# A change to a kernel

A Trainium2 kernel in Tile for eight cores. Each change is traced through the code before it is run; then its result is given, and at the end why.

## The inputs

From the reference program:

~~~python
kernel_name = 'mk_pixart_seq_d1_seqx_r4_5fe24f'
~~~

The reference program's inputs, by name, type and shape, before any split over the cores:

~~~text
x: bfloat16 [16, 256, 256]
cond_1024: bfloat16 [16, 256]
ctx_1024: bfloat16 [16, 256, 256]
L0_xcond_W_mod: bfloat16 [256, 1536]
L0_xcond_b_mod: bfloat16 [1536]
L0_xcond_W_qkv: bfloat16 [256, 768]
L0_xcond_b_qkv: bfloat16 [768]
L0_xcond_W_proj: bfloat16 [256, 256]
L0_xcond_b_proj: bfloat16 [256]
L0_xcond_W_qc: bfloat16 [256, 256]
L0_xcond_b_qc: bfloat16 [256]
L0_xcond_W_kvc: bfloat16 [256, 512]
L0_xcond_b_kvc: bfloat16 [512]
L0_xcond_W_cproj: bfloat16 [256, 256]
L0_xcond_b_cproj: bfloat16 [256]
L0_xcond_W_mlp1: bfloat16 [256, 1024]
L0_xcond_b_mlp1: bfloat16 [1024]
L0_xcond_W_mlp2: bfloat16 [1024, 256]
L0_xcond_b_mlp2: bfloat16 [256]
~~~

## The kernel

This version passes the check below.

~~~python
from concourse import bass, mybir
from concourse.libnrt import PhysicalAddress
from concourse.masks import make_identity
from concourse.replica_groups import get_dma_mask_from_physical, logical_to_physical_core_id
ACT = mybir.ActivationFunctionType
ALU = mybir.AluOpType
AX = mybir.AxisListType
BF = mybir.dt.bfloat16
F32 = mybir.dt.float32
I32 = mybir.dt.int32
EPS = 1e-6
SAFE = 65536.0
W8 = ("core_a", "core_b", "hbm")
def input_shard_spec():
    return {
        "x": (W8, None, None),
        "cond_1024": (W8, None),
        "ctx_1024": (W8, None, None),
    }
def kernel(tc, ins, outs):
    nc = tc.nc
    out = outs[0]
    g = lambda n: ins["L0_xcond_" + n]
    with (
        tc.sbuf_pool(name="w", bufs=1) as wp,
        tc.psum_pool(name="ps", bufs=2) as pS,
        tc.psum_pool(name="pv", bufs=1) as pV,
        tc.psum_pool(name="pa", bufs=1) as pA,
        tc.psum_pool(name="pb", bufs=1) as pB,
        tc.psum_pool(name="pn", bufs=1) as pN,
    ):
        sb = lambda shape, dt, name: wp.tile(shape, dt, name=name)
        pC = [pA, pB]
        bank = lambda name, pool: pool.tile([128, 2, 256], F32, name=name, tag="M")
        bankb = lambda name, pool: pool.tile([128, 2, 512], BF, name=name, tag="M")
        big = lambda name: pS.tile([128, 2, 2, 256], F32, name=name, tag="S")
        xt = [sb([128, 2, 256], BF, f"x{b}") for b in range(2)]
        ct = [sb([128, 2, 256], BF, f"c{b}") for b in range(2)]
        rowsC = sb([4, 128], BF, "rowsC")
        rowsM = sb([128, 128], BF, "rowsM")
        sel = sb([128, 12, 2], BF, "sel")
        nc.vector.memset(rowsM[:], 0.0)
        nc.vector.memset(rowsM[32:33, :], 1.0)
        nc.vector.memset(sel[:], 0.0)
        nc.vector.memset(sel[32:33, 2:4, :], 1.0)
        nc.vector.memset(sel[32:33, 8:10, :], 1.0)
        rowsA = sb([6, 128], BF, "rowsA")
        rowsB = sb([6, 128], BF, "rowsB")
        brow = sb([128, 3, 256], BF, "brow")
        bgate = sb([128, 2, 256], BF, "bgate")
        wmod = sb([128, 2, 1536], BF, "wmod")
        wqkv = sb([128, 2, 768], BF, "wqkv")
        wproj = sb([128, 2, 256], BF, "wproj")
        wqc = sb([128, 2, 256], BF, "wqc")
        wkvc = sb([128, 2, 512], BF, "wkvc")
        wcproj = sb([128, 2, 256], BF, "wcproj")
        wm1 = sb([128, 2, 1024], BF, "wm1")
        wm2 = sb([128, 8, 256], BF, "wm2")
        kc = lambda w: w.rearrange("(k p) n -> p k n", p=128)
        tok = lambda t, b: t[b].rearrange("(p j) d -> p j d", j=2)
        vec = lambda v: v.rearrange("(c p) -> c p", p=128)
        row = lambda v, lo: v[lo:lo + 256].unsqueeze(0)
        with tc.block(schedule_with_timeline_sim=True):
            nc.sync.dma_start(out=xt[0][:], in_=tok(ins["x"], 0))
            nc.scalar.dma_start(out=rowsC[:], in_=ins["cond_1024"].rearrange("b (k p) -> (b k) p", p=128))
            nc.scalar.preload_act_table_set("natural_log_exp_and_others")
            dma = nc.sync.dma_start
            dma(out=wmod[:, :, 0:512], in_=kc(g("W_mod"))[:, :, 0:512])
            dma(out=rowsM[0:12, :], in_=vec(g("b_mod")))
            dma(out=wqkv[:], in_=kc(g("W_qkv")))
            dma(out=rowsA[:], in_=vec(g("b_qkv")))
            dma(out=xt[1][:], in_=tok(ins["x"], 1))
            dma(out=wmod[:, :, 512:768], in_=kc(g("W_mod"))[:, :, 512:768])
            dma(out=wproj[:], in_=kc(g("W_proj")))
            dma(out=ct[0][:], in_=tok(ins["ctx_1024"], 0))
            dma(out=wkvc[:], in_=kc(g("W_kvc")))
            dma(out=rowsB[0:2, :], in_=vec(g("b_qc")))
            dma(out=rowsB[2:6, :], in_=vec(g("b_kvc")))
            dma(out=wqc[:], in_=kc(g("W_qc")))
            dma(out=ct[1][:], in_=tok(ins["ctx_1024"], 1))
            dma(out=wcproj[:], in_=kc(g("W_cproj")))
            dma(out=wmod[:, :, 768:1536], in_=kc(g("W_mod"))[:, :, 768:1536])
            dma(out=wm2[:], in_=kc(g("W_mlp2")))
            dma(out=wm1[:], in_=kc(g("W_mlp1")))
            ident = sb([128, 128], BF, "ident")
            make_identity(nc, ident[:])
            nc.gpsimd.tensor_copy(sel[0:12, :, :], ident[0:12, 0:12].unsqueeze(2).to_broadcast([12, 12, 2]))
            bm1 = sb([128, 512], BF, "bm1")
            ones2 = sb([128, 2, 256], BF, "ones2")
            nc.gpsimd.memset(bgate[:], 0.0)
            nc.gpsimd.memset(bm1[:], 0.0)
            nc.gpsimd.tensor_copy(ones2[:], ident[:, 0:2].unsqueeze(2).to_broadcast([128, 2, 256]))
            nc.gpsimd.memset(brow[:], 0.0)
            for i in range(2):
                dma(out=bgate[0:1, i, :], in_=row(g("b_mod"), 512 + 768 * i))
            dma(out=bm1[0:2, :].rearrange("e (i p) -> e i p", p=128), in_=g("b_mlp1").rearrange("(i e p) -> e i p", e=2, p=128))
            for i, nm in enumerate(("b_proj", "b_cproj", "b_mlp2")):
                dma(out=brow[0:1, i, :], in_=row(g(nm), 0))
            ones = sb([128, 128], BF, "ones")
            nc.vector.memset(ones[:], 1.0)
            mhalf = sb([128, 2], F32, "mhalf")
            nc.gpsimd.memset(mhalf[:], -0.5)
            epsb = sb([128, 1], F32, "epsb")
            nc.vector.memset(epsb[:], EPS)
            vaug = {}
            for a in "sc":
                for b in range(2):
                    vaug[a, b] = sb([128, 2, 16, 17], BF, f"vaug{a}{b}")
                    nc.gpsimd.memset(vaug[a, b][:, :, :, 16:17], 1.0)
            blk8b = sb([128, 8], BF, "blk8b")
            blk8 = sb([128, 8], F32, "blk8")
            with nc.allow_low_precision("sums of 0/1 entries"):
                nc.vector.tensor_reduce(blk8b[:], ident[:].rearrange("p (h s) -> p h s", s=16), axis=AX.X, op=ALU.add)
            nc.vector.tensor_copy(blk8[:], blk8b[:])
            prod = sb([128, 4], F32, "prod")
            blkf = sb([128, 128], BF, "blkf")
            nc.vector.tensor_copy(blkf[:].rearrange("p (h s) -> p h s", s=16), blk8b[:].unsqueeze(2).to_broadcast([128, 8, 16]))
            def stats(src, name, on_pool, into=None):
                st = sb([128, 2, 6], F32, name + "st")
                mv, rs = into or (sb([128, 2, 2], F32, name + "mv"), sb([128, 2], F32, name + "rs"))
                for j in range(2):
                    nc.vector.bn_stats(st[:, j, :], src[:, j, :])
                for j in range(2):
                    nc.vector.bn_aggr(mv[:, j, :], st[:, j, :])
                if on_pool:
                    ve = sb([128, 2], F32, name + "ve")
                    nc.vector.tensor_scalar(ve[:], mv[:, :, 1], EPS, None, ALU.add)
                    nc.gpsimd.tensor_tensor(rs[:], ve[:], mhalf[:], ALU.pow)
                else:
                    lv = sb([128, 2], F32, name + "lv")
                    nc.scalar.activation(lv[:], mv[:, :, 1], ACT.Ln, bias=epsb[:])
                    nc.scalar.activation(rs[:], lv[:], ACT.Exp, scale=-0.5)
                return mv, rs
            def norm_T(src, name, xT, on_pool, eng, mod_b=None, on_act_T=False, pool=None, evac_act=False, split=False, known=None):
                mv, rs = known or stats(src, name, on_pool)
                if split:
                    yield
                xn = sb([128, 2, 256], BF, name + "xn")
                for j in range(2):
                    eng.tensor_scalar(xn[:, j, :], src[:, j, :], mv[:, j, 0:1], rs[:, j:j + 1], ALU.subtract, ALU.mult)
                yield
                tp = bankb(name + "tp", pool)
                tpv = tp[:, 0, :].rearrange("p (c t) -> p c t", c=2)
                tp2 = bankb(name + "tq", pN) if on_act_T else None
                for c in range(2):
                    for j in range(2):
                        dst = tp2[:, 0, j * 128:(j + 1) * 128] if on_act_T and c else tpv[:, c, j * 128:(j + 1) * 128]
                        nc.tensor.transpose(dst, xn[:, j, c * 128:(c + 1) * 128], ident[:])
                if mod_b is None:
                    copy(xT[:], tpv, evac_act)
                else:
                    i0, b = mod_b
                    for c in range(2):
                        if on_act_T and c:
                            nc.scalar.activation(xT[:, c, :], tp2[:, 0, 0:256], ACT.Identity, scale=mod[:, i0 + 2 + c, b:b + 1], bias=mod[:, i0 + c, b:b + 1])
                        else:
                            nc.vector.tensor_scalar(xT[:, c, :], tpv[:, c, :], mod[:, i0 + 2 + c, b:b + 1], mod[:, i0 + c, b:b + 1], ALU.mult, ALU.add)
                yield
            def chan_mm(ps, w, lo, xT):
                for k in range(2):
                    nc.tensor.matmul(ps, lhsT=w[:, k, lo:lo + 128], rhs=xT[:, k, :], start=k == 0, stop=k == 1)
            def tok_mm(ps, w, lo, xT, j, nk=2):
                for k in range(nk):
                    nc.tensor.matmul(ps, lhsT=xT[:, k, j * 128:(j + 1) * 128], rhs=w[:, k, lo:lo + 256], start=k == 0, stop=k == nk - 1)
            def tok_mm2(ps, w, xT, bias):
                nk = xT.shape[1]
                nc.tensor.matmul(ps[:], lhsT=ones[:], rhs=bias.unsqueeze(1).to_broadcast([128, 2, 256]), start=True, stop=False)
                for k in range(nk):
                    for j in range(2):
                        mm = nc.tensor.matmul(ps[:, j, :], lhsT=xT[:, k, j * 128:(j + 1) * 128], rhs=w[:, k, :], start=False, stop=k == nk - 1 and j == 1)
                return mm
            def copy(dst, src, on_act):
                if on_act:
                    nc.scalar.copy(dst, src)
                else:
                    nc.vector.tensor_copy(dst, src)
            def make_q(w, lo, xT, bcol, q, n, b):
                ps = [bank(f"{n}qp", pC[b]), bank(f"{n}qq", pC[1 - b])]
                for m in range(2):
                    chan_mm(ps[m][:, 0, :], w, lo + m * 128, xT)
                nc.vector.tensor_scalar(q[:, 0, :], ps[0][:, 0, :], bcol(0), None, ALU.add)
                nc.scalar.activation(q[:, 1, :], ps[1][:, 0, :], ACT.Identity, bias=bcol(1))
                yield
            def make_k(w, lo, xT, k, n, on_act, pool=None):
                ps = bank(f"{n}kp", pool)
                for m in range(2):
                    chan_mm(ps[:, m, :], w, lo + m * 128, xT)
                copy(k[:], ps[:], on_act)
                yield
            def make_v(w, lo, xT, va, n, on_act, pool=None):
                ps = bank(f"{n}vp", pool)
                for j in range(2):
                    tok_mm(ps[:, j, :], w, lo, xT, j)
                copy(va[:, :, :, 0:16], ps[:].rearrange("p j (h d) -> p j h d", d=16), on_act)
                yield
            def head_max(sq, mx, n, pool):
                ps = bank(n + "np", pool)
                for i in range(4):
                    c, tt = i // 2, i % 2
                    nc.tensor.matmul(ps[:, 0, i * 8:i * 8 + 8], lhsT=sq[:, c, tt * 128:(tt + 1) * 128], rhs=blk8b[:], start=True, stop=True)
                nc.vector.tensor_reduce(mx, ps[:, 0, 0:32], axis=AX.X, op=ALU.max)
                yield
            def sq_max(t, mx, n, eng, pool):
                sq = sb([128, 2, 256], BF, n + "sq")
                eng.tensor_tensor(sq[:], t[:], t[:], ALU.mult)
                yield
                yield from head_max(sq, mx, n, pool)
            def guard(n, ai, mx, k, ks, pool):
                ps = bank(n + "pr", pool)
                for i in (1, 0):
                    nc.tensor.matmul(ps[:, 0, i * 128:(i + 1) * 128], lhsT=mx[:, i:i + 1].to_broadcast([128, 128]), rhs=ident[:], start=True, stop=True)
                m2 = sb([128, 2], F32, n + "m2")
                rec = sb([128, 1], F32, n + "rec")
                nc.vector.tensor_reduce(m2[:], ps[:, 0, :].rearrange("p (i k) -> p i k", i=2), axis=AX.X, op=ALU.max)
                nc.vector.tensor_scalar(prod[:, ai:ai + 1], m2[:, 0:1], m2[:, 1:2], SAFE, ALU.mult, ALU.max)
                nc.vector.reciprocal(rec[:], prod[:, ai:ai + 1])
                last["ks", ai] = nc.vector.tensor_scalar(ks[:], k[:], rec[:], SAFE, ALU.mult, ALU.mult)
                yield
            last = {}
            def mask_q(qm, q, how):
                for h in range(8):
                    o = qm[:, :, h, :]
                    if how[h] == "d":
                        r = slice(16 * h, 16 * h + 16)
                        nc.sync.dma_start(out=qm[r, :, h, :], in_=q[r, :, :])
                    elif how[h] == "a":
                        nc.scalar.activation(o, q[:], ACT.Copy, scale=blk8[:, h:h + 1])
                    else:
                        eng = nc.vector if how[h] == "v" else nc.gpsimd
                        eng.tensor_scalar(o, q[:], blk8[:, h:h + 1], None, ALU.mult)
                yield
            def q_bound():
                ps = bank("gram", pN)
                for c in range(2):
                    sl_ = slice(c * 128, (c + 1) * 128)
                    for k in range(2):
                        nc.tensor.matmul(ps[:, c, 0:128], lhsT=wqc[:, k, sl_], rhs=wqc[:, k, sl_], start=k == 0, stop=k == 1)
                ab = sb([128, 2, 128], BF, "gabs")
                nc.scalar.activation(ab[:], ps[:, :, 0:128], ACT.Abs)
                bsq = sb([128, 2], BF, "bsq")
                nc.vector.tensor_tensor(bsq[:], colsB[:, 0:2], colsB[:, 0:2], ALU.mult)
                yield
                pr = bank("gsum", pN)
                for c in range(2):
                    nc.tensor.matmul(pr[:, 0, c * 8:c * 8 + 8], lhsT=ab[:, c, :], rhs=blk8b[:], start=True, stop=True)
                nc.tensor.matmul(pr[:, 1, 0:2], lhsT=blkf[:], rhs=bsq[:], start=True, stop=True)
                sel = sb([128, 2, 8], F32, "gsel")
                rsum = sb([128, 2], F32, "grs")
                nc.vector.tensor_tensor(sel[:], pr[:, 0, 0:16].rearrange("p (c h) -> p c h", c=2), blk8[:].unsqueeze(1).to_broadcast([128, 2, 8]), ALU.mult)
                nc.vector.tensor_reduce(rsum[:], sel[:], axis=AX.X, op=ALU.add)
                nc.vector.tensor_scalar(rsum[:], rsum[:], 1.15 * 256 * 1.02, None, ALU.mult)
                bs = sb([128, 2], F32, "gbs")
                nc.vector.tensor_scalar(bs[:], pr[:, 1, 0:2], 7.667 * 1.02, None, ALU.mult)
                nc.vector.tensor_tensor(rsum[:], rsum[:], bs[:], ALU.add)
                for b in range(2):
                    nc.vector.tensor_tensor(T["cmx", b][:, 0:1], rsum[:, 0:1], rsum[:, 1:2], ALU.max)
                yield
            colsA = sb([128, 6], F32, "colsA")
            colsB = sb([128, 6], F32, "colsB")
            sl = sb([128, 2, 2], BF, "sl")
            mod = sb([128, 8, 2], F32, "mod")
            cA = lambda i: colsA[:, i:i + 1]
            cB = lambda i: colsB[:, i:i + 1]
            def mod_cols(i0, src0, name, pool):
                ps = bank(name, pool)
                pv = ps[:, 0, 0:8]
                for i in range(4):
                    o = pv[:, 2 * i:2 * i + 2]
                    for k in range(2):
                        nc.tensor.matmul(o, lhsT=wmod[:, k, (src0 + i) * 128:(src0 + i + 1) * 128], rhs=sl[:, :, k], start=k == 0, stop=False)
                    nc.tensor.matmul(o, lhsT=rowsM[:], rhs=sel[:, src0 + i, :], start=False, stop=True)
                last["mod", i0] = nc.vector.tensor_copy(mod[:, i0:i0 + 4, :], pv.rearrange("p (i b) -> p i b", b=2))
            def cond_path():
                pc = bankb("cc_ps", pA)
                nc.tensor.transpose(pc[:, 0, 0:4], rowsC[:], ident[0:4, 0:4])
                cc = sb([128, 4], F32, "cc")
                cl = sb([128, 4], F32, "cl")
                ce = sb([128, 4], F32, "ce")
                nc.vector.tensor_scalar(cl[:], pc[:, 0, 0:4], -80.0, None, ALU.max)
                nc.scalar.activation(ce[:], cl[:], ACT.Exp, scale=-1.0)
                nc.vector.tensor_copy(cc[:], pc[:, 0, 0:4])
                nc.vector.tensor_scalar(ce[:], ce[:], 1.0, None, ALU.add)
                nc.vector.reciprocal(ce[:], ce[:])
                nc.vector.tensor_tensor(sl[:].rearrange("p b k -> p (b k)"), ce[:], cc[:], ALU.mult)
                mod_cols(0, 0, "modA", pB)
                ps = bankb("colsA_ps", pN)
                nc.tensor.transpose(ps[:, 0, 0:6], rowsA[:], ident[0:6, 0:6])
                nc.scalar.copy(colsA[:], ps[:, 0, 0:6])
            def colsB_path():
                pb = bankb("colsB_ps", pN)
                ps = pb[:, 0, :]
                nc.tensor.transpose(ps[:, 0:6], rowsB[:], ident[0:6, 0:6])
                nc.vector.tensor_copy(colsB[:], ps[:, 0:6])
                yield
            sbc = sb([128, 2, 2, 128], BF, "sbc")
            def sbc_path():
                nc.gpsimd.tensor_copy(sbc[:], sl[:].unsqueeze(3).to_broadcast([128, 2, 2, 128]))
                yield
            wpg = [sb([128, 2, 256], BF, f"wpg{b}") for b in range(2)]
            wm2g = [sb([128, 8, 256], BF, f"wm2g{b}") for b in range(2)]
            bpg = [sb([128, 256], BF, f"bpg{b}") for b in range(2)]
            bm2g = [sb([128, 256], BF, f"bm2g{b}") for b in range(2)]
            def gate(b, lo, bi, w, wg, nk, bi2, bg_row, n):
                pb = bank(n, pN)
                ps = pb[:, 0, :]
                for k in range(2):
                    nc.tensor.matmul(ps, lhsT=sbc[:, b, k, :], rhs=wmod[:, k, lo:lo + 256], start=k == 0, stop=False)
                nc.tensor.matmul(ps, lhsT=ones[:], rhs=bgate[:, bi, :], start=False, stop=True)
                gt = sb([128, 256], BF, n + "s")
                nc.scalar.copy(gt[:], ps)
                with tc.high_priority(offset=-4000 if nk == 8 else 0):
                    for k in range(nk):
                        nc.gpsimd.tensor_tensor(wg[:, k, :], w[:, k, :], gt[:], ALU.mult)
                nc.gpsimd.tensor_tensor(bg_row[:], brow[:, bi2, :], gt[:], ALU.mult)
                yield
            def chain(*gens):
                for x in gens:
                    yield from x
            def weave(*gens):
                gens = list(gens)
                while gens:
                    for x in list(gens):
                        if next(x, "end") == "end":
                            gens.remove(x)
                        else:
                            yield
            def low(gen):
                while True:
                    with tc.high_priority(offset=-1500):
                        if next(gen, "end") == "end":
                            return
                    yield
            def drain(x):
                for _ in x:
                    pass
            T = {}
            for b in range(2):
                for nm in ("sx", "tx", "ux", "vx", "sq", "sk", "cq", "ck", "so", "co", "sot", "cot", "sks", "cks"):
                    T[nm, b] = sb([128, 2, 256], BF, f"{nm}{b}")
                for nm in ("sqm", "cqm"):
                    T[nm, b] = sb([128, 2, 8, 256], BF, f"{nm}{b}")
                for nm in ("smx", "cmx"):
                    T[nm, b] = sb([128, 2], BF, f"{nm}{b}")
                for nm in ("x1", "x2"):
                    T[nm, b] = sb([128, 2, 256], F32, f"{nm}{b}")
            def self_prep_0():
                n, q, k = "s0", T["sq", 0], T["sk", 0]
                yield from norm_T(xt[0], n, T["sx", 0], False, nc.vector, (0, 0), True, pA)
                pq = bank(f"{n}qp", pB)
                pk = bank(f"{n}kp", pA)
                for m in range(2):
                    chan_mm(pq[:, m, :], wqkv, m * 128, T["sx", 0])
                for m in range(2):
                    chan_mm(pk[:, m, :], wqkv, 256 + m * 128, T["sx", 0])
                qsq = sb([128, 2, 256], BF, n + "qsq")
                ksq = sb([128, 2, 256], BF, n + "ksq")
                for m in range(2):
                    nc.vector.tensor_scalar(q[:, m, :], pq[:, m, :], cA(m), None, ALU.add)
                nc.scalar.activation(ksq[:], pk[:], ACT.Square)
                nc.scalar.copy(k[:], pk[:])
                nc.vector.tensor_tensor(qsq[:], q[:], q[:], ALU.mult)
                drain(head_max(ksq, T["smx", 0][:, 1:2], n + "nk", pB))
                drain(head_max(qsq, T["smx", 0][:, 0:1], n + "nq", pN))
                drain(guard(n, 0, T["smx", 0], k, T["sks", 0], pA))
                drain(mask_q(T["sqm", 0], q, "vvvvaadd"))
                drain(make_v(wqkv, 512, T["sx", 0], vaug["s", 0], n, True, pA))
            def self_prep_1():
                b, n = 1, "s1"
                q, k = T["sq", b], T["sk", b]
                g0 = norm_T(xt[b], n, T["sx", b], True, nc.vector, (0, b), False, pB, split=True)
                with tc.issue_after(last["mod", 0].ins):
                    next(g0)
                with tc.issue_after(last["ks", 0].ins):
                    next(g0)
                    drain(g0)
                pq = bank(f"{n}qp", pB)
                pk = bank(f"{n}kp", pA)
                for m in range(2):
                    chan_mm(pq[:, m, :], wqkv, m * 128, T["sx", b])
                for m in range(2):
                    chan_mm(pk[:, m, :], wqkv, 256 + m * 128, T["sx", b])
                for m in range(2):
                    nc.vector.tensor_scalar(q[:, m, :], pq[:, m, :], cA(m), None, ALU.add)
                nc.scalar.copy(k[:], pk[:])
                qsq = sb([128, 2, 256], BF, n + "qsq")
                ksq = sb([128, 2, 256], BF, n + "ksq")
                nc.vector.tensor_tensor(qsq[:], q[:], q[:], ALU.mult)
                nc.vector.tensor_tensor(ksq[:], k[:], k[:], ALU.mult)
                drain(head_max(qsq, T["smx", b][:, 0:1], n + "nq", pB))
                drain(head_max(ksq, T["smx", b][:, 1:2], n + "nk", pA))
                drain(mask_q(T["sqm", b], q, "vvvvdddd"))
                drain(guard(n, b, T["smx", b], k, T["sks", b], pB))
                drain(make_v(wqkv, 512, T["sx", b], vaug["s", b], n, True, pA))
                yield
            def ctx_prep(b):
                n = f"t{b}"
                with tc.issue_after(last["ks", 0].ins):
                    g0 = norm_T(ct[b], n, T["tx", b], True, nc.vector, pool=pN, evac_act=True)
                    next(g0)
                yield
                yield from g0
                yield from make_k(wkvc, 0, T["tx", b], T["ck", b], n, True, pN)
                yield from make_v(wkvc, 256, T["tx", b], vaug["c", b], n, True, pN)
                yield from sq_max(T["ck", b], T["cmx", b][:, 1:2], n + "nk", nc.vector, pN)
                yield from guard(n, 2 + b, T["cmx", b], T["ck", b], T["cks", b], pN)
            def post_self(b, n):
                ps = bank(f"{n}pp", pC[1 - b])
                tok_mm2(ps, wpg[b], T["sot", b], bpg[b][:])
                nc.vector.tensor_tensor(T["x1", b][:], ps[:], xt[b][:], ALU.add)
                yield
                yield from norm_T(T["x1", b], n, T["ux", b], True, nc.vector, pool=pC[b])
                yield from make_q(wqc, 0, T["ux", b], lambda m: cB(m), T["cq", b], n, b)
            def cross_residual(b, n):
                ps = bank(f"{n}pp", pC[1 - b])
                last["pp", n] = tok_mm2(ps, wcproj, T["cot", b], brow[:, 1, :])
                nc.vector.tensor_tensor(T["x2", b][:], ps[:], T["x1", b][:], ALU.add)
                yield
            def cross_norm(b, n, known=None):
                yield from norm_T(T["x2", b], n, T["vx", b], True, nc.vector, (4, b), known is not None, pool=pC[b], known=known)
            def finish_chunk(a, b, c, pv, n):
                o = T[a + "o", b]
                pvv = pv[:, 0:272].rearrange("p (t h d) -> p t h d", t=2, d=17)
                rec = sb([128, 2, 8], F32, n + "rec")
                nc.vector.reciprocal(rec[:], pvv[:, :, :, 16])
                nc.vector.tensor_tensor(
                    o[:, :, c * 128:(c + 1) * 128].rearrange("p t (h d) -> p t h d", d=16),
                    pvv[:, :, :, 0:16], rec[:].unsqueeze(3).to_broadcast([128, 2, 8, 16]), ALU.mult)
                o_transpose(a, b, c, n)
                yield
            def o_transpose(a, b, c, n):
                o = T[a + "o", b]
                tb = bankb(n + "tp", pC[b])
                tp = tb[:, 0, :]
                for t in range(2):
                    nc.tensor.transpose(tp[:, t * 128:(t + 1) * 128], o[:, t, c * 128:(c + 1) * 128], ident[:])
                bcol = cA(4 + c) if a == "s" else cB(4 + c)
                nc.vector.tensor_scalar(T[a + "ot", b][:, c, :], tp[:, 0:256], bcol, None, ALU.add)
            order = [("s", 0), ("s", 1), ("c", 0), ("c", 1)]
            tiles = [(a, b, c, hp) for a, b in order for c in range(2) for hp in range(4)]
            g_a = lambda: chain(sbc_path(), colsB_path(), gate(0, 512, 0, wproj, wpg[0], 2, 0, bpg[0], "ga0"), gate(1, 512, 0, wproj, wpg[1], 2, 0, bpg[1], "ga1"))
            g_m = lambda: chain(late_mod(), gate(0, 1280, 1, wm2, wm2g[0], 8, 2, bm2g[0], "gm0"), gate(1, 1280, 1, wm2, wm2g[1], 8, 2, bm2g[1], "gm1"))
            def late_mod():
                mod_cols(4, 6, "modM", pN)
                yield
            pvt = {}
            pend = []
            def do_pv(tl, P):
                a, b, c, hp = tl
                if hp == 0:
                    pvt[a, b, c] = pV.tile([128, 512], F32, name=f"pv{a}{b}{c}", tag="V")
                pv = pvt[a, b, c]
                for u in range(2):
                    hl = 2 * hp + u
                    for t in range(2):
                        for kk in range(2):
                            last["pv"] = nc.tensor.matmul(pv[:, t * 136 + hl * 17:t * 136 + hl * 17 + 17], lhsT=P[:, kk, u, t * 128:(t + 1) * 128], rhs=vaug[a, b][:, kk, c * 8 + hl, :], start=kk == 0, stop=kk == 1)
                if hp == 3:
                    drain(finish_chunk(a, b, c, pv, f"f{a}{b}{c}"))
            cond_path()
            nc.gpsimd.memset(T["sqm", 0][:, :, 6:8, :], 0.0)
            drain(self_prep_0())
            for b, nm in ((1, "sqm"), (0, "cqm"), (1, "cqm")):
                nc.gpsimd.memset(T[nm, b][:, :, 4:8, :], 0.0)
            warm = pV.tile([128, 512], F32, name="warm", tag="V")
            for i in range(90):
                nc.tensor.matmul(warm[:, 0:128], lhsT=ones[:], rhs=ones[:], start=True, stop=True)
            def scores(a, b):
                for tl in [t for t in tiles if t[:2] == (a, b)]:
                    _, _, c, hp = tl
                    S = big("S")
                    for kk in range(2):
                        nc.tensor.matmul(S[:, kk, :, :], lhsT=T[a + "ks", b][:, c, kk * 128:(kk + 1) * 128], rhs=T[a + "qm", b][:, c, 2 * hp:2 * hp + 2, :], start=True, stop=True)
                    P = wp.tile([128, 2, 2, 256], BF, name="P", tag="P", bufs=16)
                    nc.scalar.activation(P[:], S[:], ACT.Exp, scale=0.25)
                    pend.append((tl, P))
            def values():
                while pend:
                    do_pv(*pend.pop(0))
            drain(self_prep_1())
            drain(chain(g_a(), q_bound(), ctx_prep(0)))
            scores("s", 0)
            values()
            drain(post_self(0, "u0"))
            drain(mask_q(T["cqm", 0], T["cq", 0], "vvvvdddd"))
            drain(chain(ctx_prep(1), g_m()))
            scores("s", 1)
            values()
            drain(post_self(1, "u1"))
            drain(mask_q(T["cqm", 1], T["cq", 1], "vvvvdddd"))
            scores("c", 0)
            values()
            drain(cross_residual(0, "v0"))
            drain(cross_norm(0, "v0"))
            fl = sb([1, 1], F32, "fl")
            flag = sb([1, 1], I32, "flag")
            nc.vector.tensor_reduce(fl[:], prod[0:1, :], axis=AX.X, op=ALU.max)
            nc.vector.tensor_scalar(flag[:], fl[:], SAFE, None, ALU.is_gt)
            scores("c", 1)
            values()
            ov = out.rearrange("(r b) (p j) d -> b p r j d", r=8, p=128)
            every = [sb([128, 8, 2, 256], BF, "every0"), sb([128, 8, 256], BF, "every1"), sb([128, 8, 256], BF, "every2")]
            def send(mine, every, dst_ov, sems, cc):
                n = len(sems)
                first = [1 + 7 * i // n for i in range(n + 1)]
                for arm in tc.SwitchCoreId([mybir.EngineType.Pool, mybir.EngineType.SP]):
                    r = arm.logical % 8
                    phys = lambda i: PhysicalAddress.from_phys(logical_to_physical_core_id(arm.logical - r + i, arm.node_id_4))
                    if r == 0:
                        nc.sync.dma_start(out=dst_ov[:, 0], in_=mine)
                        for i in range(n):
                            us = range(first[i], first[i + 1])
                            inc = sum(bin(get_dma_mask_from_physical(phys(u).phys, arm.pa.phys)).count("1") for u in us)
                            part = slice(us[0], us[-1] + 1)
                            cc.wait_inc(sems[i], inc, acquire=[every[:, part]])
                            nc.sync.dma_start(out=dst_ov[:, part], in_=every[:, part])
                    else:
                        dst = phys(0)
                        mask = get_dma_mask_from_physical(arm.pa.phys, dst.phys)
                        i = [r < f for f in first[1:]].index(True)
                        cc.remote_dma(every[:, r], mine, remote_sem=sems[i], pid=dst.pnc, routing_id=dst.rid, dma_engine_mask=mask)
            ys = [sb([128, 2, 256], BF, "y0"), sb([128, 256], BF, "y10"), sb([128, 256], BF, "y11")]
            y = {(0, 0): ys[0][:, 0], (0, 1): ys[0][:, 1], (1, 0): ys[1][:], (1, 1): ys[2][:]}
            st1 = (sb([128, 2, 2], F32, "v1mv"), sb([128, 2], F32, "v1rs"))
            hT = [sb([128, 8, 256], BF, f"hT{b}") for b in range(2)]
            def mlp1_bias(H, i):
                for m in range(2):
                    nc.tensor.matmul(H[i][:, m, :, :], lhsT=bm1[:, (2 * i + m) * 128:(2 * i + m + 1) * 128], rhs=ones2[:], start=True, stop=False)
            def mlp1_mm(b, H, i):
                for m in range(4):
                    c = 4 * i + m
                    for k in range(2):
                        nc.tensor.matmul(H[i][:, m // 2, m % 2, :], lhsT=wm1[:, k, c * 128:(c + 1) * 128], rhs=T["vx", b][:, k, :], start=False, stop=k == 1 and m % 2 == 1)
            def gelu(b, H):
                for i in range(4):
                    nc.scalar.activation(hT[b][:, 2 * i:2 * i + 2, :], H[i // 2][:, i % 2], ACT.Gelu_apprx_tanh)
            def mlp2(b, n):
                for j in range(2):
                    ps = bank(f"{n}{j}", pC[j])
                    nc.tensor.matmul(ps[:, 0, :], lhsT=ones[:], rhs=bm2g[b][:], start=True, stop=False)
                    for k in range(8):
                        nc.tensor.matmul(ps[:, 0, :], lhsT=hT[b][:, k, j * 128:(j + 1) * 128], rhs=wm2g[b][:, k, :], start=False, stop=k == 7)
                    nc.vector.tensor_tensor(y[b, j], ps[:, 0, :], T["x2", b][:, j, :], ALU.add)
            drain(cross_residual(1, "v1"))
            stats(T["x2", 1], "v1", True, st1)
            H0 = [big(f"h0{i}") for i in range(2)]
            with tc.issue_after(last["pv"].ins):
                mlp1_bias(H0, 0)
                mlp1_mm(0, H0, 0)
            with tc.issue_after(last["pp", "v1"].ins):
                mlp1_bias(H0, 1)
                mlp1_mm(0, H0, 1)
            gelu(0, H0)
        fl_eng = [mybir.EngineType.PE, mybir.EngineType.Activation, mybir.EngineType.DVE, mybir.EngineType.Pool, mybir.EngineType.SP]
        rv = nc.values_load(flag[0:1, 0:1], engines=fl_eng, min_val=0, max_val=1)
        def exact_attention(a, b):
            q, k, va, o = T[a + "q", b], T[a + "k", b], vaug[a, b], T[a + "o", b]
            with tc.For_i(0, 8) as h:
                qh = wp.tile([128, 2, 256], BF, name="xq", tag="xq", bufs=1)
                vh = wp.tile([128, 2, 2, 17], BF, name="xvh", tag="xvh", bufs=1)
                nc.vector.tensor_tensor(qh[:], q[:], blk8[:, bass.ds(h, 1)].unsqueeze(2).to_broadcast([128, 2, 256]), ALU.mult)
                for kk in range(2):
                    nc.vector.tensor_copy(vh[:, kk].unsqueeze(2), va[:, kk].rearrange("p (c h) d -> p c h d", c=2)[:, :, bass.ds(h, 1), :])
                pv = pV.tile([128, 512], F32, name="xpv", tag="V")
                pvv = pv[:, 0:68].rearrange("p (t c d) -> p t c d", t=2, c=2)
                for c in range(2):
                    for t in range(2):
                        S = bank("xs", pN)
                        nc.tensor.matmul(S[:, 0, :], lhsT=qh[:, c, t * 128:(t + 1) * 128], rhs=k[:, c, :], start=True, stop=True)
                        mx = wp.tile([128, 1], F32, name="xm", tag="xm", bufs=2)
                        nc.vector.tensor_reduce(mx[:], S[:, 0, :], axis=AX.X, op=ALU.max)
                        nc.vector.tensor_scalar(mx[:], mx[:], -0.25, None, ALU.mult)
                        P = wp.tile([128, 256], BF, name="xp", tag="xp", bufs=2)
                        nc.scalar.activation(P[:], S[:, 0, :], ACT.Exp, scale=0.25, bias=mx[:])
                        pt = bankb("xt", pC[b])
                        for kk in range(2):
                            nc.tensor.transpose(pt[:, 0, kk * 128:(kk + 1) * 128], P[:, kk * 128:(kk + 1) * 128], ident[:])
                        PT = wp.tile([128, 2, 128], BF, name="xpt", tag="xpt", bufs=2)
                        nc.vector.tensor_copy(PT[:], pt[:, 0, 0:256].rearrange("p (k t) -> p k t", k=2))
                        for kk in range(2):
                            nc.tensor.matmul(pvv[:, t, c, :], lhsT=PT[:, kk, :], rhs=vh[:, kk, c, :], start=kk == 0, stop=kk == 1)
                rec = wp.tile([128, 2, 2], F32, name="xr", tag="xr", bufs=1)
                nc.vector.reciprocal(rec[:], pvv[:, :, :, 16])
                for t in range(2):
                    nc.vector.tensor_tensor(
                        o[:, t, :].rearrange("p (c h d) -> p c h d", c=2, h=8)[:, :, bass.ds(h, 1), :],
                        pvv[:, t, :, 0:16].unsqueeze(2), rec[:, t, :].unsqueeze(2).unsqueeze(3).to_broadcast([128, 2, 1, 16]), ALU.mult)
            for c in range(2):
                o_transpose(a, b, c, f"xf{a}{b}{c}")
        with tc.If(rv > 0):
            for b in range(2):
                exact_attention("s", b)
                drain(post_self(b, f"xu{b}"))
                exact_attention("c", b)
                drain(cross_residual(b, f"xv{b}"))
            drain(cross_norm(0, "xv0"))
            HX = [big(f"hx{i}") for i in range(2)]
            for i in range(2):
                mlp1_bias(HX, i)
                mlp1_mm(0, HX, i)
            gelu(0, HX)
            stats(T["x2", 1], "xv1", True, st1)
        with tc.block(schedule_with_timeline_sim=True):
            drain(cross_norm(1, "v1", st1))
            H1 = [big(f"h1{i}") for i in range(2)]
            for i in range(2):
                mlp1_bias(H1, i)
            for i in range(2):
                mlp1_mm(1, H1, i)
            mlp2(0, "y0")
            gelu(1, H1)
            mlp2(1, "y1")
        with tc.collective(replica_groups=[list(range(8))], shared_outs=[e[:] for e in every], sems=4) as cc:
            cc.wait_entry_barrier(synchronizes=[])
            send(ys[0][:], every[0], ov[0], cc.sems[0:1], cc)
            send(ys[1][:], every[1], ov[1, :, :, 0], cc.sems[1:2], cc)
            send(ys[2][:], every[2], ov[1, :, :, 1], cc.sems[2:4], cc)
~~~

## The check

Each version is built for the chip and then run in the instruction-level simulator with its race detector on. The run must end, and the outputs must be finite and agree with the reference within bounds. A version can fail by a data race, a semaphore race, a deadlock, NaN or inf, wrong values, a read of memory that it has not written, or a refusal by the build. The simulator fills memory that was never written with NaN and refuses most reads of bytes that still belong to an earlier tile. Tile gives a tile its slot at its first write; tiles of one tag take their slots in the order in which the code first writes them, while other ready work may be reordered; a deadlock over slots is found when the kernel is built.

## Change 1, to the kernel above

~~~diff
--- before.py
+++ after.py
@@ -45,7 +45,7 @@
         nc.vector.memset(sel[32:33, 2:4, :], 1.0)
         nc.vector.memset(sel[32:33, 8:10, :], 1.0)
         rowsA = sb([6, 128], BF, "rowsA")
-        rowsB = sb([6, 128], BF, "rowsB")
+        rowsB = sb([14, 128], BF, "rowsB")
         brow = sb([128, 3, 256], BF, "brow")
         bgate = sb([128, 2, 256], BF, "bgate")
         wmod = sb([128, 2, 1536], BF, "wmod")
@@ -76,6 +76,7 @@
             dma(out=wkvc[:], in_=kc(g("W_kvc")))
             dma(out=rowsB[0:2, :], in_=vec(g("b_qc")))
             dma(out=rowsB[2:6, :], in_=vec(g("b_kvc")))
+            dma(out=rowsB[6:14, :], in_=vec(g("b_mlp1")))
             dma(out=wqc[:], in_=kc(g("W_qc")))
             dma(out=ct[1][:], in_=tok(ins["ctx_1024"], 1))
             dma(out=wcproj[:], in_=kc(g("W_cproj")))
@@ -174,13 +175,23 @@
                     nc.scalar.copy(dst, src)
                 else:
                     nc.vector.tensor_copy(dst, src)
-            def make_q(w, lo, xT, bcol, q, n, b):
+            def make_q(w, lo, xT, bcol, q, n, b, masked):
                 ps = [bank(f"{n}qp", pC[b]), bank(f"{n}qq", pC[1 - b])]
                 for m in range(2):
                     chan_mm(ps[m][:, 0, :], w, lo + m * 128, xT)
                 nc.vector.tensor_scalar(q[:, 0, :], ps[0][:, 0, :], bcol(0), None, ALU.add)
-                nc.scalar.activation(q[:, 1, :], ps[1][:, 0, :], ACT.Identity, bias=bcol(1))
-                yield
+                if masked is not None:
+                    mask_c(masked, q, 0)
+                nc.vector.tensor_scalar(q[:, 1, :], ps[1][:, 0, :], bcol(1), None, ALU.add)
+                if masked is not None:
+                    for c in range(2):
+                        for h in range(4, 8):
+                            r = slice(16 * h, 16 * h + 16)
+                            nc.sync.dma_start(out=masked[r, c, h, :], in_=q[r, c, :])
+                yield
+            def mask_c(qm, q, c):
+                for h in range(4):
+                    nc.vector.tensor_scalar(qm[:, c, h, :], q[:, c, :], blk8[:, h:h + 1], None, ALU.mult)
             def make_k(w, lo, xT, k, n, on_act, pool=None):
                 ps = bank(f"{n}kp", pool)
                 for m in range(2):
@@ -256,7 +267,7 @@
                     nc.vector.tensor_tensor(T["cmx", b][:, 0:1], rsum[:, 0:1], rsum[:, 1:2], ALU.max)
                 yield
             colsA = sb([128, 6], F32, "colsA")
-            colsB = sb([128, 6], F32, "colsB")
+            colsB = sb([128, 14], F32, "colsB")
             sl = sb([128, 2, 2], BF, "sl")
             mod = sb([128, 8, 2], F32, "mod")
             cA = lambda i: colsA[:, i:i + 1]
@@ -289,8 +300,8 @@
             def colsB_path():
                 pb = bankb("colsB_ps", pN)
                 ps = pb[:, 0, :]
-                nc.tensor.transpose(ps[:, 0:6], rowsB[:], ident[0:6, 0:6])
-                nc.vector.tensor_copy(colsB[:], ps[:, 0:6])
+                nc.tensor.transpose(ps[:, 0:14], rowsB[:], ident[0:14, 0:14])
+                nc.vector.tensor_copy(colsB[:], ps[:, 0:14])
                 yield
             sbc = sb([128, 2, 2, 128], BF, "sbc")
             def sbc_path():
@@ -403,15 +414,15 @@
                 yield from make_v(wkvc, 256, T["tx", b], vaug["c", b], n, True, pN)
                 yield from sq_max(T["ck", b], T["cmx", b][:, 1:2], n + "nk", nc.vector, pN)
                 yield from guard(n, 2 + b, T["cmx", b], T["ck", b], T["cks", b], pN)
-            def post_self(b, n):
+            def post_self(b, n, masked=None):
                 ps = bank(f"{n}pp", pC[1 - b])
                 tok_mm2(ps, wpg[b], T["sot", b], bpg[b][:])
                 nc.vector.tensor_tensor(T["x1", b][:], ps[:], xt[b][:], ALU.add)
                 yield
                 yield from norm_T(T["x1", b], n, T["ux", b], True, nc.vector, pool=pC[b])
-                yield from make_q(wqc, 0, T["ux", b], lambda m: cB(m), T["cq", b], n, b)
+                yield from make_q(wqc, 0, T["ux", b], lambda m: cB(m), T["cq", b], n, b, masked)
             def cross_residual(b, n):
-                ps = bank(f"{n}pp", pC[1 - b])
+                ps = bank(f"{n}pp", [pB, pN][b])
                 last["pp", n] = tok_mm2(ps, wcproj, T["cot", b], brow[:, 1, :])
                 nc.vector.tensor_tensor(T["x2", b][:], ps[:], T["x1", b][:], ALU.add)
                 yield
@@ -480,16 +491,17 @@
             drain(chain(g_a(), q_bound(), ctx_prep(0)))
             scores("s", 0)
             values()
-            drain(post_self(0, "u0"))
-            drain(mask_q(T["cqm", 0], T["cq", 0], "vvvvdddd"))
-            drain(chain(ctx_prep(1), g_m()))
+            drain(post_self(0, "u0", T["cqm", 0]))
+            drain(ctx_prep(1))
             scores("s", 1)
             values()
-            drain(post_self(1, "u1"))
-            drain(mask_q(T["cqm", 1], T["cq", 1], "vvvvdddd"))
+            mask_c(T["cqm", 0], T["cq", 0], 1)
+            drain(post_self(1, "u1", T["cqm", 1]))
+            drain(g_m())
             scores("c", 0)
             values()
             drain(cross_residual(0, "v0"))
+            mask_c(T["cqm", 1], T["cq", 1], 1)
             drain(cross_norm(0, "v0"))
             fl = sb([1, 1], F32, "fl")
             flag = sb([1, 1], I32, "flag")
@@ -535,21 +547,30 @@
                     nc.scalar.activation(hT[b][:, 2 * i:2 * i + 2, :], H[i // 2][:, i % 2], ACT.Gelu_apprx_tanh)
             def mlp2(b, n):
                 for j in range(2):
-                    ps = bank(f"{n}{j}", pC[j])
+                    ps = bank(f"{n}{j}", [pB, pN][j])
                     nc.tensor.matmul(ps[:, 0, :], lhsT=ones[:], rhs=bm2g[b][:], start=True, stop=False)
                     for k in range(8):
                         nc.tensor.matmul(ps[:, 0, :], lhsT=hT[b][:, k, j * 128:(j + 1) * 128], rhs=wm2g[b][:, k, :], start=False, stop=k == 7)
                     nc.vector.tensor_tensor(y[b, j], ps[:, 0, :], T["x2", b][:, j, :], ALU.add)
+            def hidden_0(pool):
+                h1, h2 = big("h01"), big("h02")
+                return [bank("h00", pool)[:], h1[:, 0], h1[:, 1], h2[:, 0]]
+            def mlp1_0(H, i):
+                for m in range(2):
+                    chan_mm(H[i][:, m, :], wm1, (2 * i + m) * 128, T["vx", 0])
+            def gelu_0(H):
+                for c in range(8):
+                    nc.scalar.activation(hT[0][:, c, :], H[c // 2][:, c % 2, :], ACT.Gelu_apprx_tanh, bias=cB(6 + c))
+            H0 = hidden_0(pA)
+            mlp1_0(H0, 0)
             drain(cross_residual(1, "v1"))
             stats(T["x2", 1], "v1", True, st1)
-            H0 = [big(f"h0{i}") for i in range(2)]
             with tc.issue_after(last["pv"].ins):
-                mlp1_bias(H0, 0)
-                mlp1_mm(0, H0, 0)
-            with tc.issue_after(last["pp", "v1"].ins):
-                mlp1_bias(H0, 1)
-                mlp1_mm(0, H0, 1)
-            gelu(0, H0)
+                for i in range(1, 4):
+                    mlp1_0(H0, i)
+            gelu_0(H0)
+            y0ps = bank("y0", pA)
+            tok_mm2(y0ps, wm2g[0], hT[0], bm2g[0][:])
         fl_eng = [mybir.EngineType.PE, mybir.EngineType.Activation, mybir.EngineType.DVE, mybir.EngineType.Pool, mybir.EngineType.SP]
         rv = nc.values_load(flag[0:1, 0:1], engines=fl_eng, min_val=0, max_val=1)
         def exact_attention(a, b):
@@ -586,6 +607,7 @@
                         pvv[:, t, :, 0:16].unsqueeze(2), rec[:, t, :].unsqueeze(2).unsqueeze(3).to_broadcast([128, 2, 1, 16]), ALU.mult)
             for c in range(2):
                 o_transpose(a, b, c, f"xf{a}{b}{c}")
+        pC[0] = pB
         with tc.If(rv > 0):
             for b in range(2):
                 exact_attention("s", b)
@@ -593,12 +615,13 @@
                 exact_attention("c", b)
                 drain(cross_residual(b, f"xv{b}"))
             drain(cross_norm(0, "xv0"))
-            HX = [big(f"hx{i}") for i in range(2)]
-            for i in range(2):
-                mlp1_bias(HX, i)
-                mlp1_mm(0, HX, i)
-            gelu(0, HX)
+            HX = hidden_0(pB)
+            for i in range(4):
+                mlp1_0(HX, i)
+            gelu_0(HX)
+            tok_mm2(y0ps, wm2g[0], hT[0], bm2g[0][:])
             stats(T["x2", 1], "xv1", True, st1)
+        pC[0] = pA
         with tc.block(schedule_with_timeline_sim=True):
             drain(cross_norm(1, "v1", st1))
             H1 = [big(f"h1{i}") for i in range(2)]
@@ -606,7 +629,7 @@
                 mlp1_bias(H1, i)
             for i in range(2):
                 mlp1_mm(1, H1, i)
-            mlp2(0, "y0")
+            nc.vector.tensor_tensor(ys[0][:], y0ps[:], T["x2", 0][:], ALU.add)
             gelu(1, H1)
             mlp2(1, "y1")
         with tc.collective(replica_groups=[list(range(8))], shared_outs=[e[:] for e in every], sems=4) as cc:
~~~

### Trace

1. Hunks in order.
- `rowsB` grows from 6 to 14 partitions. A new DMA fills `rowsB[6:14, :]` from `b_mlp1`.
- `make_q` takes `masked`, its second half moves from ACT to DVE, and it issues 8 small DMAs. `mask_c` is new: 4 DVE ops for one c.
- `colsB` becomes [128, 14], with a wider transpose and copy.
- `post_self` passes `masked` on. `cross_residual` uses `[pB, pN][b]`.
- The sequence changes: `g_m` moves after `post_self(1)`, and two late `mask_c` calls appear.
- `mlp2` uses banks `[pB, pN]`. `hidden_0`, `mlp1_0` and `gelu_0` are new. `y0ps` sits in `pA`, tag "M".
- `pC[0] = pB` holds around the If. The If rewrites `y0ps`. The last block adds `y0ps` to `x2` into `ys[0]`.

2. Bias columns. `rowsB[0:2]`, `[2:6]` and `[6:14]` cover all 14 rows (256 + 512 + 1024 values in rows of 128). `transpose(ps[:, 0:14], rowsB[:], ident[0:14, 0:14])` writes 14 bf16 slots. The Trainium skill says a 2-byte transpose writes in pairs; 14 is even with unit step, so every slot lands where named. Column 6+c holds chunk c of `b_mlp1`. The old readers `cB(0..1)` and `cB(4..5)` keep their columns. `colsB` grows by 32 bytes per partition, so no space sum is needed.

3. Is every byte of `cqm` written before the scores? For b=0, heads 4-7 are zeroed by `memset(T[nm, b][:, :, 4:8, :], 0.0)`, then `masked[r, c, h, :]` gets rows 64-79 for h=4 up to 112-127 for h=7, for c=0 and 1. Heads 0-3 at c=0 come from `mask_c(masked, q, 0)` after q's first half is written. Heads 0-3 at c=1 come from `mask_c(T["cqm", 0], T["cq", 0], 1)`, which precedes `scores("c", 0)`. For b=1 the matching call follows `cross_residual(0)` and precedes `scores("c", 1)`. Nothing is left unwritten. `mask_c` is defined after `make_q` but before any call.

4. Operands of the changed q path: `tensor_scalar(q[:, 1, :], ps[1][:, 0, :], bcol(1), ...)` has one PSUM tensor input, an fp32 column scalar and a bf16 SBUF output, which VectorE may do. The DMAs touch SBUF only, with no cast.

5. `g_m` later: who needs it? `cross_norm(0)` reads `mod[:, 4:8]`, and `tok_mm2(y0ps, ...)` reads `wm2g[0]` and `bm2g[0]`. Both come after `drain(g_m())` in code. The order on `pN` becomes the `ctx_prep(1)` tiles, modM, gm0, gm1, v1pp. Each is read by work that needs no later `pN` tile, so no slot cycle forms.

6. `pA` order by hand in the first block: u1pp (`pC[0]`), u1qq, the f-c0 transposes, v0tp, then h00, then y0. The `scores("c", 1)` chunks use `pC[1]`, which is `pB`. Cross residual 1 now uses `pN`, so nothing else asks for `pA` while h00 is held. h00 is freed after `gelu_0` chunks 0 and 1; y0's first write needs all eight gelus anyway. The gelus need only H0 and `colsB`.

7. Tag "S": `hidden_0` takes two `big` tiles after all score tiles. Trips: i=0 uses h00, i=1 `h1[:, 0]`, i=2 `h1[:, 1]`, i=3 `h2[:, 0]`, each [128, 2, 256] and one 2 KiB bank. `h2[:, 1]` is neither written nor read. Chunk c = 2i+m writes columns `c*128`; `gelu_0` reads `H[c // 2][:, c % 2, :]` with `cB(6 + c)`: c=0, 5 and 7 map to H[0][0], H[2][1] and H[3][1]. These agree.

8. Accumulation bits: in `mlp1_0`, the m=1 `start` clears the bits of the bank, but the m=0 group is complete by then and its data stays. In `tok_mm2` the bias matmul opens both halves at once (512 columns), then 16 matmuls add with `start=False`. `brow` is zero outside row 0, so the all-ones sum gives the bias once. `hT[0]` has `shape[1]` 8, matching `wm2g[0]`.

9. `issue_after(last["pv"].ins)` holds `mlp1_0` trips 1-3 behind the last PV matmul on PE. That matmul depends on score exps and slots freed before H0's. No back edge appears.

10. `y0ps` across the If: does anything there ask for `pA`? With `pC[0] = pB`, both entries are `pB`. `exact_attention` uses `pN`, `pV` and `pC[b]`; `post_self` and `cross_norm` use `pC`; `cross_residual` uses `pB`/`pN`; `hidden_0(pB)` uses `pB`. None takes `pA`, so the one held slot blocks nobody.

11. Inside the If, `make_q` now takes both banks from `pB`, which has one slot. The write of `ps[1]` is coded before the read of `ps[0]`. Can this deadlock? `ps[0]`'s only reader is the DVE `tensor_scalar(q[:, 0, :], ...)`, which depends on `ps[0]`'s matmuls and `colsB`, not on `ps[1]`. It is ready work on another engine, may be scheduled ahead of the blocked matmul, and frees the slot. PE order then holds `ps[0]` matmuls, a wait on DVE, `ps[1]` matmuls: no cycle.

12. Untaken If: `y0ps` keeps the value written in the first block. Taken If: `x2`, `vx`, `hT` and then `y0ps` are recomputed, beginning with `start=True`. Afterwards `tensor_tensor(ys[0][:], y0ps[:], T["x2", 0][:], ALU.add)` has one PSUM input and fills both j before `send` reads `ys[0]`.

13. Last block: `cross_norm(1)` takes `pB` and `pN`, and `mlp2(1)` takes `pB` then `pN` after them. `pC[0] = pA` is restored but `pA` is not requested. The name "y0" appears as an SBUF tile too; the earlier version already had "y10" and "y11" in both memories.

14. Weighing: no fault was found. The riskiest new access is `y0ps` kept in the one-slot `pA` through the If, closed by `pC[0] = pB`. The residual doubt is the shared one-slot `pB` in the If's `make_q`, closed by the DVE read that depends only on `ps[0]`. The forecast is a pass.

Verdict before the run: it passes the check (chance of passing: 81 in 100).

### Result

The version passed the check.

## Why change 1 passed

A near version deadlocked:

~~~text
concourse.bass_interp.DeadlockException: Deadlock detected!
Tile xt_1424 (needed by I-1399, BassTileLoopBlock from kernel.py::578) is waiting for a slot of tag 'M' of pool 'pa' (bufs=1); all of that tag's slots are held by y0_1366.
If the tiles on a line above must be live at the same time, raise bufs= for their tag or give some of them another tag.
Core 0 deadlocked waiting for tile slot xt_1424 (space=PSUM, bytes=262144, tag=Some("M_pa_104")) in instruction I-1399
Core 0, ins I-1478, InstMatmult from kernel.py::446 deadlocked waiting for instruction I-1475, InstTensorTensor from kernel.py::605 to complete in instruction I-1478
[cut]
~~~

From that version to this one:

~~~diff
--- before.py
+++ after.py
@@ -548,12 +548,12 @@
             def mlp2(b, n):
                 for j in range(2):
-                    ps = bank(f"{n}{j}", [pA, pN][j])
+                    ps = bank(f"{n}{j}", [pB, pN][j])
                     nc.tensor.matmul(ps[:, 0, :], lhsT=ones[:], rhs=bm2g[b][:], start=True, stop=False)
                     for k in range(8):
                         nc.tensor.matmul(ps[:, 0, :], lhsT=hT[b][:, k, j * 128:(j + 1) * 128], rhs=wm2g[b][:, k, :], start=False, stop=k == 7)
                     nc.vector.tensor_tensor(y[b, j], ps[:, 0, :], T["x2", b][:, j, :], ALU.add)
-            def hidden_0():
+            def hidden_0(pool):
                 h1, h2 = big("h01"), big("h02")
-                return [bank("h00", pA)[:], h1[:, 0], h1[:, 1], h2[:, 0]]
+                return [bank("h00", pool)[:], h1[:, 0], h1[:, 1], h2[:, 0]]
             def mlp1_0(H, i):
                 for m in range(2):
@@ -562,5 +562,5 @@
                 for c in range(8):
                     nc.scalar.activation(hT[0][:, c, :], H[c // 2][:, c % 2, :], ACT.Gelu_apprx_tanh, bias=cB(6 + c))
-            H0 = hidden_0()
+            H0 = hidden_0(pA)
             mlp1_0(H0, 0)
             drain(cross_residual(1, "v1"))
@@ -608,4 +608,5 @@
             for c in range(2):
                 o_transpose(a, b, c, f"xf{a}{b}{c}")
+        pC[0] = pB
         with tc.If(rv > 0):
             for b in range(2):
@@ -615,5 +616,5 @@
                 drain(cross_residual(b, f"xv{b}"))
             drain(cross_norm(0, "xv0"))
-            HX = hidden_0()
+            HX = hidden_0(pB)
             for i in range(4):
                 mlp1_0(HX, i)
@@ -621,4 +622,5 @@
             tok_mm2(y0ps, wm2g[0], hT[0], bm2g[0][:])
             stats(T["x2", 1], "xv1", True, st1)
+        pC[0] = pA
         with tc.block(schedule_with_timeline_sim=True):
             drain(cross_norm(1, "v1", st1))
~~~

The riskiest spot is `y0ps = bank("y0", pA)`. Pool `pA` has `bufs=1` and one tag "M". `y0ps` is first written in the first block, and its last reader, `nc.vector.tensor_tensor(ys[0][:], y0ps[:], ...)`, stands after the If. So no tile inside the If may ask for `pA`.

The near version did ask. Its `exact_attention` drew `bankb("xt", pC[b])` with `pC[0]` still `pA`. The message says so: `xt_1424` waits for a slot of tag 'M' of pool 'pa', held by `y0_1366`. The holder is released only after the If, and the waiter sits in a loop inside it. The wait of I-1478 on I-1475 is likely a consequence, a matmul behind the stuck loop.

In this version `pC[0] = pB` sends `xt`, the `o_transpose` tiles and the `pC` tiles of `post_self` and `cross_norm` to `pB`. `HX = hidden_0(pB)` moves `h00`, which would likely have been the next tile to wait on `pA`. `cross_residual` uses `[pB, pN][b]`. Nothing in the If then asks for `pA`, and `tok_mm2(y0ps, ...)` there rewrites the tile already held.

The rule comes from the message and the pool declaration: a one-slot tag cannot serve a new tile while a tile with a later reader holds it.

On a chip. No chip run of this version is shown, and a pass in the simulator leaves that open.

The trace in hindsight. The forecast was right, and step 10 decided it by going through the helpers called in the If and finding none that takes `pA`. Its list leaves out `pS`, from which `hidden_0` takes its two `big` tiles; that does not touch the conclusion about `pA`.

Step 6 is false in "y0's first write needs all eight gelus anyway". That write is the bias matmul of `tok_mm2`, with `lhsT=ones[:]` and `bm2g[0]`; it reads no `hT`, so it needs no gelu result. It waits for the slot of `h00`, hence for `gelu_0` chunks 0 and 1 only. The absence of a cycle stands, because those two gelus need only `H0` and `colsB`. Step 7 is worded wrongly in "writes columns `c*128`": those are the columns of `wm1` that chunk c reads, and it writes `H[i][:, m, :]`; the mapping it checks is right.

The pass settles the doubt of step 11: with both entries of `pC` equal to `pB`, `make_q` builds because the DVE read of `ps[0]` frees the slot. The values of the taken If are not shown by the printed result.

To carry over. When a change keeps a PSUM tile of a one-slot tag live across an If, list every tile requested inside the If, pool aliases such as `pC[b]` and helper functions included, and check that none asks for that slot.
